# A change to a kernel

A Trainium2 kernel in raw Bass. Each change is traced through the code before it is run; then its result is given, and at the end why.

## The inputs

From the reference program:

~~~python
kernel_name = 'mk_prb_d1_jaxref_r4_24a59b'
_drawn_inputs = setup_inputs
def setup_inputs(seed: int=0):
    np.random.seed(seed)
    _w = jnp.asarray
    def _L0_attn_setup():
        import jax, jax.numpy as jnp
        import numpy as np
        H = 16
        key = jax.random.key(seed)
        ks = jax.random.split(key, 7)
        B, L, D, d = (1, 256, 256, 256 // H)
        s = 0.02
        return {'x': jax.random.normal(ks[0], (B, L, D), jnp.float32), 'Wq': jax.random.normal(ks[1], (D, D), jnp.float32) * s, 'Wk': jax.random.normal(ks[2], (D, D), jnp.float32) * s, 'Wv': jax.random.normal(ks[3], (D, D), jnp.float32) * s, 'Wo': jax.random.normal(ks[4], (D, D), jnp.float32) * s, 'gw': jax.random.normal(ks[5], (1, d), jnp.float32) * s, 'sw': jax.random.normal(ks[6], (1, d), jnp.float32) * s}
    _L0_attn_in = _L0_attn_setup()
    def _L0_ffn_setup():
        import jax, jax.numpy as jnp
        import numpy as np
        def _bitlinear(x, w_latent):
            scale = jax.lax.stop_gradient(jnp.clip(jnp.mean(jnp.abs(w_latent), axis=1, keepdims=True), 1e-05, None))
            tern = jnp.clip(jnp.round(w_latent / scale), -1.0, 1.0)
            w = w_latent + jax.lax.stop_gradient(tern - w_latent)
            return x @ (w * scale).T
        key = jax.random.key(seed)
        ks = jax.random.split(key, 6)
        dim, hidden, rank = (256, 1024, 16)
        B, S = (4, 1024)
        x = jax.random.normal(ks[0], (B, S, dim), dtype=jnp.float32)
        w_fc = 0.02 * jax.random.normal(ks[1], (hidden, dim), dtype=jnp.float32)
        w_proj = 0.02 * jax.random.normal(ks[2], (dim, hidden), dtype=jnp.float32)
        u = 0.02 * jax.random.normal(ks[3], (hidden, rank), dtype=jnp.float32)
        v = 0.02 * jax.random.normal(ks[4], (rank, dim), dtype=jnp.float32)
        fast_b = jax.random.normal(ks[5], (rank, rank), dtype=jnp.float32)
        gate = jnp.float32(0.05)
        return {'x': x, 'fast_b': fast_b, 'w_fc': w_fc, 'w_proj': w_proj, 'u': u, 'v': v, 'gate': gate}
    _L0_ffn_in = _L0_ffn_setup()
    _d = {'L0_attn_x': _L0_attn_in['x'], 'L0_attn_Wq': _L0_attn_in['Wq'], 'L0_attn_Wk': _L0_attn_in['Wk'], 'L0_attn_Wv': _L0_attn_in['Wv'], 'L0_attn_Wo': _L0_attn_in['Wo'], 'L0_attn_gw': _L0_attn_in['gw'], 'L0_attn_sw': _L0_attn_in['sw'], 'L0_ffn_fast_b': _L0_ffn_in['fast_b'], 'L0_ffn_w_fc': _L0_ffn_in['w_fc'], 'L0_ffn_w_proj': _L0_ffn_in['w_proj'], 'L0_ffn_u': _L0_ffn_in['u'], 'L0_ffn_v': _L0_ffn_in['v'], 'L0_ffn_gate': _L0_ffn_in['gate']}
    _x0 = _d['L0_attn_x']
    _d['L0_attn_x'] = jax.random.normal(jax.random.fold_in(jax.random.key(seed), 1), (8, 1024, 256), dtype=_x0.dtype)
    del _x0
    return _d
def setup_inputs(seed=0):
    import zlib
    import numpy as np
    out = dict(_drawn_inputs(seed))
    spreads = {}
    factors = {'L0_attn_Wq': 4.262,
     'L0_attn_Wk': 4.38,
     'L0_attn_Wv': 4.216,
     'L0_attn_Wo': 4.226,
     'L0_attn_gw': 8.0,
     'L0_attn_sw': 4.544,
     'L0_ffn_fast_b': 8.0,
     'L0_ffn_u': 8.0,
     'L0_ffn_v': 8.0,
     'L0_ffn_w_fc': 8.0}
    for name, (base, spread) in spreads.items():
        noise = np.random.default_rng([zlib.crc32(name.encode()), seed]).standard_normal(out[name].shape)
        drawn = base * np.exp(spread * noise) if base else spread * noise
        out[name] = jnp.asarray(drawn.astype(out[name].dtype))
    for name, factor in factors.items():
        out[name] = (out[name] * factor).astype(out[name].dtype)
    return out
~~~

## The kernel

This version passes the check below. Parts that the changes do not touch are left out, as marked.

~~~python
from contextlib import ExitStack
import numpy as np
import concourse.bass as bass
from concourse import mybir
F32 = mybir.dt.float32
F32R = mybir.dt.float32r
F16 = mybir.dt.float16
I32 = mybir.dt.int32
ALU = mybir.AluOpType
ACT = mybir.ActivationFunctionType
AX = mybir.AxisListType
P = 128
B, L, D = 8, 1024, 256
H, HD = 16, 16
HID = 1024
RANK = 16
KT = D // P
HT = HID // P
UNIT = 256
CH = UNIT // P
NU = L // UNIT
PAIRS = H // 2
LOGITS = D + RANK
# ... lines 24 to 32 stand in the diff
    return not isinstance(b, int) or 0 <= b < B
def upto(b, u, per_unit, k):
    return (b * NU + u) * per_unit + k + 1
def started(value):
    return not isinstance(value, int) or value > 0
def gated_attention_ternary_ffn(nc, x, w_qk, w_qkvz_t, wo_t, gates, low_rank, w_fc, w_proj, shapes, out):
    x_v = x.rearrange("b l d -> (b l) d").rearrange("(t c p) d -> t p c d", c=CH, p=P)
    out_v = out.rearrange("b l d -> (b l) d").rearrange("(t c p) d -> t p c d", c=CH, p=P)
    with ExitStack() as ctx:
        def sb(name, shape, dt=F32):
            return ctx.enter_context(nc.sbuf_tensor(name, shape, dt))
        def psum(name):
            return ctx.enter_context(nc.psum_tensor(name, [P, 512], F32))
        def sem(name):
            return ctx.enter_context(nc.semaphore(name))
        shapes_sb = sb("shapes_sb", [P, 3 * P + KT * H])
        ident_sb = shapes_sb[:, 0:P]
# ... lines 50 to 56 stand in the diff
        wtok_l = sb("wtok_l", [P, KT, WTOK], F32R)
        wo_stage = sb("wo_stage", [P, KT, D])
# ... lines 59 to 89 left out
        xn = sb("xn", [P, 2, CH, D])
        xt_h = sb("xt_h", [P, NU, CH, KT, P], F32R)
# ... lines 92 to 103 stand in the diff
        log_den = sb("log_den", [P, CH, H])
        before = sb("before", [P, 2, CH, H])
# ... lines 106 to 109 left out
        write = sb("write", [P, 2, CH, H])
        decay_out = sb("decay_out", [P, CH, H])
# ... lines 112 to 118 stand in the diff
        attn_h = sb("attn_h", [P, 2, CH, KT, P], F32R)
# ... lines 120 to 123 left out
        sq_l = sb("sq_l", [P, 4, 512], F32R)
# ... lines 125 to 133 stand in the diff
        rank_nat = y_both[:, 0:2].rearrange("p g c n -> p (g c n)").rearrange("p (t n) -> p t n", t=HT)
        front_a = psum("front_a")
        front_b = psum("front_b")
        score_bank = [psum("score_a"), psum("score_b")]
        attn_bank = psum("attn_bank")
# ... lines 139 to 142 left out
        z_l_done = sem("z_l_done")
        x_loaded = [sem(f"x_loaded{i}") for i in range(NU)]
        heads_loaded = sem("heads_loaded")
# ... lines 146 to 149 left out
        zeroed = sem("zeroed")
# ... lines 151 to 154 left out
        wtok_h_done = sem("wtok_h_done")
# ... lines 156 to 164 left out
        xn_done = sem("xn_done")
# ... lines 166 to 178 stand in the diff
        log_den_done = sem("log_den_done")
        before_step = sem("before_step")
        log_c_done = sem("log_c_done")
# ... lines 182 to 186 left out
        decay_t_done = sem("decay_t_done")
        v_pad_done = sem("v_pad_done")
        score_full = sem("score_full")
        mask_done = sem("mask_done")
        values_done = sem("values_done")
        attn_full = sem("attn_full")
# ... lines 193 to 210 left out
        PE_HEAD_SUM, PE_SMALL, PE_RANK = 1, 2, 3
# ... lines 212 to 217 stand in the diff
            flat = v_pad[:, par, c].rearrange("p h x -> p (h x)")[:, first * 2 * HD:(first + count) * 2 * HD]
            return flat.rearrange("p (g s e) -> p g s e", s=4, e=HD)[:, :, 0:4:3, :]
        block = ctx.enter_context(nc.Block())
        @block.sync
        def _(sp):
            def load(b, u):
                if not exists(b):
                    return
                if started(upto(b, u, 1, 0) - NU):
                    sp.wait_ge(y_out_done, upto(b, u, 1, 0) - NU)
                sp.dma_start(x_sb[:, u], x_v[b * NU + u]).then_inc(x_loaded[u], 16)
            def store(b, u):
                if not exists(b):
# ... lines 231 to 247 stand in the diff
                for u in range(NU):
# ... lines 249 to 252 left out
            for par in range(2):
                sp.wait_ge(stored[par], 16 * B * NU // 2)
        @block.gpsimd
        def _(pool):
# ... lines 257 to 278 left out
            def values_and_decay(b, u):
# ... lines 280 to 287 left out
                for c in range(CH):
                    if c == CH - 1:
                        pool.wait_ge(decay_out_done, upto(b, u, 1, 0))
                        if started(upto(b, u, FILLS, GCT) - FILLS):
                            pool.wait_ge(front_full, upto(b, u, FILLS, GCT) - FILLS)
                    val = vg[:, par, c, 0:D].rearrange("p (g s e) -> p g s e", s=2, e=HD)
                    fac = heads_bc(write[:, par, c], HD).rearrange("p (g s) e -> p g s e", s=2)
                    nc.gpsimd.tensor_tensor(v_heads(par, c, 0, H), val, fac, ALU.mult).then_inc(v_pad_done, 1)
# ... lines 296 to 298 left out
            def diagonal_state(b, u, c):
                if not exists(b):
                    return
# ... lines 302 to 308 stand in the diff
                    return
                pb, pu = unit_after(b, u, -2)
# ... lines 311 to 316 left out
                nc.gpsimd.tensor_tensor(attn_l[:, u % 2, c], attn[:, c], attn_h[:, u % 2, c].bitcast(F32),
                                        ALU.subtract).then_inc(attn_l_done, 1)
# ... lines 319 to 366 left out
        def _(act):
            def filled(b, u, fill):
                act.wait_ge(front_full, upto(b, u, FILLS, fill))
                return front_a if fill in FRONT_A else front_b
            def rstd_guess(b, u):
                if not exists(b):
                    return
                par = u % 2
                act.wait_ge(ln_ready, upto(b, u, 1, 0))
                nc.scalar.activation(log_var[:, par], var_eps[:, par], ACT.Ln).then_inc(log_var_done, 1)
                act.wait_ge(log_var_done, upto(b, u, 1, 0))
                nc.scalar.activation(guess[:, par], log_var[:, par], ACT.Exp, scale=-0.5).then_inc(guess_done, 1)
            def xt_high(b, u):
                if not exists(b):
                    return
                bank = filled(b, u, XT)
                pb, pu = unit_after(b, u, -NU)
                if exists(pb):
# ... lines 385 to 407 stand in the diff
                act.wait_ge(vg_done, upto(b, u, CH, CH - 1))
                pb, pu = unit_after(b, u, -1)
# ... lines 410 to 413 left out
            def gate_log(b, u):
# ... lines 415 to 417 left out
                pb, pu = unit_after(b, u, -1)
                if exists(pb):
# ... lines 420 to 456 stand in the diff
                act.wait_ge(log_c_done, upto(b, u, 1, 0))
# ... lines 458 to 461 left out
            def decay_transposed(b, u):
                if not exists(b):
                    return
                bank = filled(b, u, GCT)
# ... lines 466 to 470 left out
            def squares(b, u, q):
                if not exists(b):
                    return
                n = q % 2
                act.wait_ge(hid_full, upto(b, u, 4, q))
                nc.scalar.activation(relu[:, n], hid_bank[n][:], ACT.Relu).then_inc(relu_done, 1)
                if started(upto(b, u, 4, q) - 2):
                    act.wait_ge(sq_l_done, upto(b, u, 4, q) - 2)
                act.wait_ge(relu_done, upto(b, u, 4, q))
                for i in range(2):
                    half = slice(i * UNIT, (i + 1) * UNIT)
                    last = nc.scalar.activation(sq[:, n, half], relu[:, n, half], ACT.Square,
                                                scale=fc_scale[:, 0, 2 * q + i:2 * q + i + 1])
# ... lines 484 to 505 stand in the diff
                for t in range(tiles):
                    last = nc.scalar.activation(scratch[:, t], nat[:, t], ACT.Abs, accum_out=scales[:, 0, t:t + 1])
                last.then_inc(abs_sums_done, 1)
# ... lines 509 to 515 stand in the diff
                                     ACT.Copy).then_inc(ffn_taken, 1)
            def rank_high(i):
                act.wait_ge(ffn_fill, RANK_FILL[i] + 1)
                nc.scalar.activation(rank_w[:, 512 * i:512 * i + 512], score_bank[i][:],
                                     ACT.Copy).then_inc(ffn_taken, 1)
            def proj_taken(i):
                act.wait_ge(ffn_fill, PROJ_FILL[i] + 1)
                nc.scalar.activation(wproj_t[:, 2 * i:2 * i + 2, :],
                                     proj_banks[i][:].rearrange("p (t n) -> p t n", t=2),
                                     ACT.Copy).then_inc(ffn_taken, 1)
            def set_up():
# ... lines 527 to 531 left out
                act.wait_ge(abs_sums_done, 1)
# ... lines 533 to 553 stand in the diff
                fc_taken(2)
# ... lines 555 to 557 left out
            act.dma_start(qk_nat, w_qk.rearrange("w (t p) n -> p w t n", p=P)).then_inc(heads_loaded, 16)
            act.dma_start(gates_sb[:], gates.rearrange("g p t -> p g t")).then_inc(heads_loaded, 16)
            act.dma_start(fc_nat, w_fc.rearrange("(t p) n -> p t n", p=P)).then_inc(fc_loaded, 16)
            act.dma_start(pj_nat, w_proj.rearrange("(t p) n -> p t n", p=P)).then_inc(proj_loaded, 16)
# ... lines 562 to 572 left out
        def _(dve):
            steps = [0]
            def count(ins):
                steps[0] += 1
                ins.then_inc(setup_v, 1)
# ... lines 578 to 640 left out
            def set_up():
# ... lines 642 to 644 left out
                waits_for_stats(*first)
# ... lines 646 to 653 stand in the diff
# ... lines 654 to 661 left out
# ... lines 662 to 676 stand in the diff
# ... lines 677 to 735 left out
            def xt_low(b, u):
                if not exists(b):
                    return
# ... lines 739 to 756 stand in the diff
# ... lines 757 to 764 left out
            def sums_before(b, u):
                if not exists(b):
                    return
                par = u % 2
# ... lines 769 to 815 left out
            def mask(b, u, c, g):
# ... lines 817 to 825 stand in the diff
                if not exists(b):
                    return
                par = u % 2
                dve.wait_ge(attn_full, upto(b, u, CH, c))
# ... lines 830 to 865 left out
            def slot(b, u):
# ... lines 867 to 880 stand in the diff
# ... lines 881 to 907 left out
# ... lines 908 to 914 stand in the diff
# ... lines 915 to 952 left out
            def set_up():
# ... lines 954 to 974 stand in the diff
# ... lines 975 to 981 left out
            def tokens_t(b, u):
                if not exists(b):
# ... lines 984 to 1059 stand in the diff
                mm(cum, ones[:], before[:, u % 2].rearrange("p c h -> p (c h)"), start=False, stop=True)
                pe.wait_ge(z3_done, upto(b, u, 1, 0))
                for c in range(CH):
                    last = nc.tensor.transpose(front_a[:, CH * H + c * P:CH * H + c * P + P], z3[:, c], ident_sb)
                last.then_inc(front_full, 1)
# ... lines 1065 to 1071 stand in the diff
                        at = (c * KT + t) * P
                        last = nc.tensor.transpose(front_b[:, at:at + P], decay_rep[:, c, t * P:t * P + P], ident_sb)
                last.then_inc(front_full, 1)
            def scores(b, u, c, g):
# ... lines 1076 to 1088 stand in the diff
                    return
                par = u % 2
                pe.wait_ge(v_pad_done, upto(b, u, CH, c))
# ... lines 1092 to 1110 stand in the diff
                    return
                pe.wait_ge(q_t_done, upto(b, u, 1, 0))
# ... lines 1113 to 1119 stand in the diff
                if not exists(b):
                    return
                bank = hid_bank[q % 2]
                if started(upto(b, u, 4, q) - 2):
                    pe.wait_ge(relu_done, upto(b, u, 4, q) - 2)
                pe.wait_ge(z_l_done, upto(b, u, 1, 0))
                for i in range(2):
                    j = 2 * q + i
                    place = bank[:, i * UNIT:(i + 1) * UNIT]
                    for t in range(KT):
                        for part in (xt_h, xt_l):
                            mm(place, wfc_t[:, t, j * P:j * P + P], part[:, u, :, t],
                               start=(t == 0 and part is xt_h), stop=False)
                    last = mm(place, rank_w[:, j * P:j * P + P], z_stack[:, u], start=False, stop=True)
                last.then_inc(hid_full, 1)
            def projected(b, u, q):
                if not exists(b):
                    return
                if q == 0:
                    pb, pu = unit_after(b, u, -1)
                    if exists(pb):
                        pe.wait_ge(y_scaled_done, upto(pb, pu, 1, 0))
                pe.wait_ge(sq_l_done, upto(b, u, 4, q))
                for i in range(2):
                    for c in range(CH):
                        for n, part in enumerate((sq_h, sq_l)):
                            at = i * UNIT + c * P
                            last = mm(y_bank[:, c * D:(c + 1) * D], part[:, q, at:at + P], wproj_t[:, 2 * q + i],
                                      start=(q == i == c == n == 0), stop=False, skip_group_check=True)
                last.then_inc(proj_done, 1)
            def attn_projected(b, u):
                if not exists(b):
                    return
                par = u % 2
# ... lines 1154 to 1162 left out
            def slot(b, u):
# ... lines 1164 to 1197 stand in the diff
                tokens_t(*after)
# ... lines 1199 to 1246 left out
~~~

## The check

Each version is built for the chip and then run in the instruction-level simulator with its race detector on. The run must end, and the outputs must be finite and agree with the reference within bounds. A version can fail by a data race, a semaphore race, a deadlock, NaN or inf, wrong values, a read of memory that it has not written, or a refusal by the build. The simulator fills memory that was never written with NaN and refuses most reads of bytes that still belong to an earlier tile. The race detector takes semaphore waits and drains, with what follows from them, as order. Queue order serves between TensorE's matmuls and transposes, except in the row-tile case below; on another engine it does not order a compute instruction's write after an earlier compute instruction's read, whatever the distance. It also counts as data races, when nothing orders them, two engines on one PSUM bank and 32-partition quadrant, reads included; two matmuls from different row tiles of one tiling mode into one bank and quadrant; and two Pool instructions in which different Q7 cores both read or both write the same 16 partitions, the cores being counted from each operand's start partition. A wait on an engine's compute instruction covers its earlier compute instructions. Most reads of SBUF or PSUM bytes last written under another tensor's name are refused, padding included.

## Change 1, to the kernel above

~~~diff
--- before.py
+++ after.py
@@ -24,9 +24,11 @@
 VG = LOGITS + 2 * H
 WTOK = 2 * D + VG
 EPS = 1e-5
-(XT, QK0, VG0, QK1, VG1, KS0, QS0, CUM, QT, KS1, QS1, GCT) = range(12)
-FILLS = 12
-FRONT_A = (XT, VG0, VG1, CUM, QS0, QS1)
+(XT, QT, KP, VG0, KT_, VG1, CUM, GCT) = range(8)
+FILLS = 8
+FRONT_A = (XT, KP, KT_, CUM)
+PART = 4
+STACK_DMAS = 2 * PART
 def unit_after(b, u, k):
     return b + (u + k) // NU, (u + k) % NU
 def exists(b):
@@ -50,7 +52,7 @@
         causal_sb = shapes_sb[:, P:2 * P]
         same_head_sb = shapes_sb[:, 2 * P:3 * P]
         head_of_sb = shapes_sb[:, 3 * P:].rearrange("p (t h) -> p t h", t=KT)
-        ident16 = sb("ident16", [P, P], F16)
+        state_mask = sb("state_mask", [P, P])
         ones = sb("ones", [P, P])
         w_stage = sb("w_stage", [P, KT, WTOK])
         wtok_h = sb("wtok_h", [P, KT, WTOK], F32R)
@@ -92,12 +94,13 @@
         z3 = sb("z3", [P, CH, P])
         z_stack = sb("z_stack", [P, NU, CH * P], F32R)
         xt_l = sb("xt_l", [P, NU, CH, KT, P], F32R)
-        qk = sb("qk", [P, 2, CH, 2 * D])
+        k_tok = sb("k_tok", [P, 2, CH, D])
         vg = sb("vg", [P, 2, CH, VG])
-        parts = sb("parts", [P, CH, 2 * H, 4, HD], F16)
-        k_stack = sb("k_stack", [P, 2, CH, PAIRS, P], F16)
-        q_diag = sb("q_diag", [P, 2, CH, PAIRS, 2, P], F16)
-        q_t = sb("q_t", [P, 2, CH, KT, P])
+        q16 = sb("q16", [P, 2, KT, UNIT], F16)
+        k16 = sb("k16", [P, 2, KT, UNIT], F16)
+        k_stack = sb("k_stack", [P, 2, PAIRS, UNIT], F16)
+        q_diag = sb("q_diag", [P, 2, PAIRS, 2, UNIT], F16)
+        q_t = sb("q_t", [P, 2, KT, UNIT])
         exp_neg = sb("exp_neg", [P, CH, 2 * H])
         gate_den = sb("gate_den", [P, CH, H])
         write_den = sb("write_den", [P, CH, H])
@@ -112,7 +115,7 @@
         decay_rep = sb("decay_rep", [P, CH, D])
         decay_t = sb("decay_t", [P, 2, CH, KT, P])
         v_pad = sb("v_pad", [P, 2, CH, H, 2 * HD])
-        masked = sb("masked", [P, 4, 512])
+        masked = sb("masked", [P, CH, 4, 512])
         state = sb("state", [P, KT, P])
         state_diag = sb("state_diag", [P, KT, P])
         attn = sb("attn", [P, CH, KT, P])
@@ -125,9 +128,9 @@
         y_both = sb("y_both", [P, 4, CH, D])
         y_scaled, y_out = y_both[:, 0:2], y_both[:, 2:4]
         fc_nat = relu_sq[:].rearrange("p g n -> p (g n)").rearrange("p (t n) -> p t n", t=HT)
-        pj_nat = masked[:].rearrange("p g n -> p (g n)").rearrange("p (t n) -> p t n", t=KT)
+        pj_nat = masked[:, 1].rearrange("p g n -> p (g n)").rearrange("p (t n) -> p t n", t=KT)
         qk_nat = y_both[:, 0:2]
-        fc_below = k_stack[:, 1].rearrange("p c g n -> p (c g n)").rearrange("p (t n) -> p t n", t=HT)
+        fc_below = k_stack[:, 1].rearrange("p g n -> p (g n)").rearrange("p (t n) -> p t n", t=HT)
         spare = y_both[:, 2:4].rearrange("p g c n -> p (g c n)").bitcast(F16)
         fc_abs = spare.rearrange("p (t n) -> p t n", t=HT)
         pj_below = spare.rearrange("p (t n) -> p t n", t=KT)
@@ -166,13 +169,14 @@
         front_full = sem("front_full")
         xt_h_done = sem("xt_h_done")
         xt_l_done = sem("xt_l_done")
-        qk_done = sem("qk_done")
         vg_done = sem("vg_done")
-        part_h_done = sem("part_h_done")
-        part_l_done = sem("part_l_done")
-        parts_done = sem("parts_done")
-        k_stack_done = sem("k_stack_done")
-        q_diag_done = sem("q_diag_done")
+        k_tok_done = sem("k_tok_done")
+        q16_h_done = sem("q16_h_done")
+        q16_l_done = sem("q16_l_done")
+        k16_h_done = sem("k16_h_done")
+        k16_l_done = sem("k16_l_done")
+        q_stacked = [sem("q_stacked_even"), sem("q_stacked_odd")]
+        k_stacked = [sem("k_stacked_even"), sem("k_stacked_odd")]
         q_t_done = sem("q_t_done")
         exp_neg_done = sem("exp_neg_done")
         dens_done = sem("dens_done")
@@ -212,6 +216,11 @@
         fc_banks = [hid_bank[0], hid_bank[1], y_bank, attn_bank]
         proj_banks = [hid_bank[0], hid_bank[1], attn_bank, y_bank]
         FC_FILL, RANK_FILL, PROJ_FILL, SCALE_ROW_FILL, FFN_FILLS = (0, 3, 4, 5), (1, 2), (6, 7, 8, 9), 10, 11
+        def stacked_upto(b, u):
+            return (b * (NU // 2) + u // 2 + 1) * 16 * STACK_DMAS
+        def by_lane(ap, t):
+            cols = ap[:, t, 0:2 * D].rearrange("p (w g s e) -> p w g s e", g=4, s=2, e=HD)
+            return cols.rearrange("p w g s e -> p w s e g")
         def heads_bc(ap, n):
             return ap.unsqueeze(len(ap.shape)).to_broadcast([*ap.shape, n])
         def v_heads(par, c, first, count):
@@ -231,17 +240,53 @@
                     return
                 sp.wait_ge(y_out_done, upto(b, u, 1, 0))
                 sp.dma_start(out_v[b * NU + u], y_out[:, u % 2]).then_inc(stored[u % 2], 16)
+            def stack_queries(b, u):
+                if not exists(b):
+                    return
+                par = u % 2
+                sp.wait_ge(q16_l_done, upto(b, u, 1, 0))
+                pb, pu = unit_after(b, u, -2)
+                if exists(pb):
+                    sp.wait_ge(score_full, upto(pb, pu, 4 * CH, 4 * CH - 1))
+                if isinstance(b, int) and b == 0 and u < 2:
+                    sp.wait_ge(zeroed, 5)
+                for s in range(2):
+                    for n, part in enumerate((0, 1, 0, 1)):
+                        rows = slice(64 * s + HD * n, 64 * s + HD * (n + 1))
+                        sp.dma_start(q_diag[rows, par, :, s, :],
+                                     q16[64 * s:64 * s + 64, part]).then_inc(q_stacked[par], 16)
+            def stack_keys(b, u):
+                if not exists(b):
+                    return
+                par = u % 2
+                sp.wait_ge(k16_l_done, upto(b, u, 1, 0))
+                pb, pu = unit_after(b, u, -2)
+                if exists(pb):
+                    sp.wait_ge(score_full, upto(pb, pu, 4 * CH, 4 * CH - 1))
+                for s in range(2):
+                    for n, part in enumerate((0, 0, 1, 1)):
+                        rows = slice(64 * s + HD * n, 64 * s + HD * (n + 1))
+                        sp.dma_start(k_stack[rows, par],
+                                     k16[64 * s:64 * s + 64, part]).then_inc(k_stacked[par], 16)
             def slot(b, u):
+                nxt = unit_after(b, u, 1)
+                stack_queries(*nxt)
+                stack_keys(*nxt)
                 load(*unit_after(b, u, 3))
                 store(*unit_after(b, u, -1))
             load(0, 0)
             sp.dma_start(shapes_sb[:], shapes).then_inc(heads_loaded, 16)
+            for s in range(2):
+                lanes = shapes[:, 2 * P:3 * P].rearrange("(g s e) n -> s e g n", g=4, s=2)[s]
+                sp.dma_start(state_mask[64 * s:64 * s + 64, :], lanes).then_inc(heads_loaded, 16)
             sp.dma_start(w_stage[:, :, 0:2 * D + LOGITS],
                          w_qkvz_t.rearrange("(t p) n -> p t n", p=P)).then_inc(tokens_w_loaded, 16)
             sp.dma_start(low_rank_sb[:], low_rank).then_inc(tokens_w_loaded, 16)
             sp.dma_start(wo_stage[:], wo_t.rearrange("(t p) n -> p t n", p=P)).then_inc(wo_loaded, 16)
             load(0, 1)
             load(0, 2)
+            stack_queries(0, 0)
+            stack_keys(0, 0)
             for u in range(NU):
                 slot(0, u)
             with sp.Fori(1, B - 1) as b:
@@ -302,7 +347,7 @@
                 pool.wait_ge(state_done, upto(b, u, CH, c))
                 if (u, c) != (NU - 1, CH - 1):
                     nc.gpsimd.tensor_tensor(state_diag[:], state[:],
-                                            same_head_sb.unsqueeze(1).to_broadcast([P, KT, P]),
+                                            state_mask[:].unsqueeze(1).to_broadcast([P, KT, P]),
                                             ALU.mult).then_inc(state_diag_done, 1)
             def attn_parts(b, u, c):
                 if not exists(b):
@@ -385,23 +430,46 @@
                     act.wait_ge(hid_full, upto(pb, pu, 4, 3))
                 nc.scalar.activation(xt_h[:, u], bank[:].rearrange("p (c t n) -> p c t n", c=CH, t=KT),
                                      ACT.Copy).then_inc(xt_h_done, 1)
-            def projected(b, u, c):
-                if not exists(b):
-                    return
-                par = u % 2
-                bank = filled(b, u, [QK0, QK1][c])
+            def query_t(b, u):
+                if not exists(b):
+                    return
+                bank = filled(b, u, QT)
+                pb, pu = unit_after(b, u, -1)
+                if exists(pb):
+                    act.wait_ge(q_stacked[1 - u % 2], stacked_upto(pb, pu))
+                nc.scalar.activation(q16[:, 0], bank[:].rearrange("p (t n) -> p t n", t=KT),
+                                     ACT.Copy).then_inc(q16_h_done, 1)
                 pb, pu = unit_after(b, u, -2)
                 if exists(pb):
                     act.wait_ge(attn_full, upto(pb, pu, CH, CH - 1))
+                nc.scalar.activation(q_t[:, u % 2], bank[:].rearrange("p (t n) -> p t n", t=KT),
+                                     ACT.Copy).then_inc(q_t_done, 1)
+            def keys(b, u):
+                if not exists(b):
+                    return
+                bank = filled(b, u, KP)
+                pb, pu = unit_after(b, u, -2)
+                if exists(pb):
+                    act.wait_ge(attn_full, upto(pb, pu, CH, CH - 1))
+                nc.scalar.activation(k_tok[:, u % 2], bank[:].rearrange("p (c n) -> p c n", c=CH),
+                                     ACT.Copy).then_inc(k_tok_done, 1)
+            def keys_high(b, u):
+                if not exists(b):
+                    return
+                bank = filled(b, u, KT_)
+                pb, pu = unit_after(b, u, -1)
+                if exists(pb):
+                    act.wait_ge(k_stacked[1 - u % 2], stacked_upto(pb, pu))
+                nc.scalar.activation(k16[:, 0], bank[:].rearrange("p (t n) -> p t n", t=KT),
+                                     ACT.Copy).then_inc(k16_h_done, 1)
+            def values_gates(b, u, c):
+                if not exists(b):
+                    return
+                bank = filled(b, u, [VG0, VG1][c])
+                pb, pu = unit_after(b, u, -2)
+                if exists(pb):
                     act.wait_ge(v_pad_done, upto(pb, pu, CH, CH - 1))
-                nc.scalar.activation(qk[:, par, c], bank[:], ACT.Copy).then_inc(qk_done, 1)
-                pb, pu = unit_after(b, u, -1)
-                if exists(pb):
-                    act.wait_ge(front_full, upto(pb, pu, FILLS, QS1))
-                nc.scalar.activation(parts[:, c, :, 0, :], bank[:].rearrange("p (h e) -> p h e", e=HD),
-                                     ACT.Copy).then_inc(part_h_done, 1)
-                bank = filled(b, u, [VG0, VG1][c])
-                nc.scalar.activation(vg[:, par, c], bank[:, 0:VG], ACT.Copy).then_inc(vg_done, 1)
+                nc.scalar.activation(vg[:, u % 2, c], bank[:, 0:VG], ACT.Copy).then_inc(vg_done, 1)
             def gate_exp(b, u):
                 if not exists(b):
                     return
@@ -420,37 +488,11 @@
                     act.wait_ge(front_full, upto(pb, pu, FILLS, CUM))
                     act.wait_ge(before_step, upto(pb, pu, 2, 1))
                 nc.scalar.activation(log_den[:], gate_den[:], ACT.Ln).then_inc(log_den_done, 1)
-            def keys_stacked(b, u, c):
-                if not exists(b):
-                    return
-                bank = filled(b, u, [KS0, KS1][c])
-                pb, pu = unit_after(b, u, -2)
-                if exists(pb):
-                    act.wait_ge(score_full, upto(pb, pu, 4 * CH, 4 * CH - 1))
-                nc.scalar.activation(k_stack[:, u % 2, c], bank[:].bitcast(F16).rearrange("p (g n) -> p g n", g=PAIRS),
-                                     ACT.Copy).then_inc(k_stack_done, 1)
-            def queries_stacked(b, u, c):
-                if not exists(b):
-                    return
-                bank = filled(b, u, [QS0, QS1][c])
-                if isinstance(b, int) and b == 0 and u < 2:
-                    act.wait_ge(zeroed, 5)
-                for half in range(2):
-                    rows = slice(64 * half, 64 * half + 64)
-                    nc.scalar.activation(q_diag[rows, u % 2, c, :, half, :],
-                                         bank[rows].bitcast(F16).rearrange("p (g n) -> p g n", g=PAIRS),
-                                         ACT.Copy).then_inc(q_diag_done, 1)
             def z_high(b, u):
                 if not exists(b):
                     return
                 bank = filled(b, u, CUM)
                 nc.scalar.activation(z_stack[:, u], bank[:, CH * H:CH * H + CH * P], ACT.Copy).then_inc(z_h_done, 1)
-            def query_t(b, u):
-                if not exists(b):
-                    return
-                bank = filled(b, u, QT)
-                nc.scalar.activation(q_t[:, u % 2], bank[:].rearrange("p (c t n) -> p c t n", c=CH, t=KT),
-                                     ACT.Copy).then_inc(q_t_done, 1)
             def decay_exp(b, u):
                 if not exists(b):
                     return
@@ -484,22 +526,20 @@
                 last.then_inc(sq_done, 1)
             def slot(b, u):
                 nxt, prev, after = unit_after(b, u, 1), unit_after(b, u, -1), unit_after(b, u, 2)
-                projected(*nxt, 0)
+                query_t(*nxt)
+                keys(*nxt)
                 squares(*prev, 0)
-                projected(*nxt, 1)
+                values_gates(*nxt, 0)
+                squares(*prev, 1)
+                keys_high(*nxt)
+                values_gates(*nxt, 1)
                 gate_exp(*nxt)
-                keys_stacked(*nxt, 0)
                 gate_log(*nxt)
-                queries_stacked(*nxt, 0)
-                squares(*prev, 1)
                 squares(*prev, 2)
                 rstd_guess(*after)
                 decay_exp(*nxt)
                 z_high(*nxt)
-                query_t(*nxt)
                 squares(*prev, 3)
-                keys_stacked(*nxt, 1)
-                queries_stacked(*nxt, 1)
                 decay_transposed(*nxt)
                 xt_high(*after)
             def abs_sums(nat, tiles, scales, scratch):
@@ -509,7 +549,10 @@
             def token_weights_high():
                 for t in range(KT):
                     act.wait_ge(setup_v, V_W_STAGE - KT + 1 + t)
-                    nc.scalar.activation(wtok_h[:, t], w_stage[:, t], ACT.Copy).then_inc(wtok_h_done, 1)
+                    nc.scalar.activation(wtok_h[:, t, 0:2 * D].rearrange("p (w s e g) -> p w s e g", s=2, e=HD, g=4),
+                                         by_lane(w_stage, t), ACT.Copy)
+                    nc.scalar.activation(wtok_h[:, t, 2 * D:], w_stage[:, t, 2 * D:],
+                                         ACT.Copy).then_inc(wtok_h_done, 1)
             def fc_taken(i):
                 act.wait_ge(ffn_fill, FC_FILL[i] + 1)
                 nc.scalar.activation(wfc_t[:, i // 2, 512 * (i % 2):512 * (i % 2) + 512], fc_banks[i][:],
@@ -533,21 +576,19 @@
                 abs_sums(pj_nat, KT, pj_scale, pj_below)
                 xt_high(*first)
                 token_weights_high()
-                projected(*first, 0)
-                projected(*first, 1)
+                query_t(*first)
+                keys(*first)
+                values_gates(*first, 0)
+                keys_high(*first)
+                values_gates(*first, 1)
                 gate_exp(*first)
-                keys_stacked(*first, 0)
                 gate_log(*first)
-                queries_stacked(*first, 0)
                 fc_taken(0)
                 rstd_guess(*second)
                 decay_exp(*first)
                 z_high(*first)
-                query_t(*first)
                 rank_high(0)
                 rank_high(1)
-                keys_stacked(*first, 1)
-                queries_stacked(*first, 1)
                 fc_taken(1)
                 decay_transposed(*first)
                 xt_high(*second)
@@ -646,8 +687,7 @@
                 moments_of(*first)
                 scalars_of(*first)
                 refine_rstd(*first)
-                dve.wait_ge(heads_loaded, 16 * 3)
-                nc.vector.tensor_copy(ident16[:], ident_sb)
+                dve.wait_ge(heads_loaded, 16 * 5)
                 head_scales()
                 dve.wait_ge(abs_sums_done, 1)
                 scales_of(fc_scale, D)
@@ -662,15 +702,20 @@
                 xt_low(*first)
                 for t in range(KT):
                     dve.wait_ge(wtok_h_done, t + 1)
-                    count(nc.vector.tensor_tensor(wtok_l[:, t], w_stage[:, t], wtok_h[:, t].bitcast(F32), ALU.subtract))
+                    lanes = "p (w s e g) -> p w s e g"
+                    nc.vector.tensor_tensor(wtok_l[:, t, 0:2 * D].rearrange(lanes, s=2, e=HD, g=4), by_lane(w_stage, t),
+                                            wtok_h[:, t, 0:2 * D].bitcast(F32).rearrange(lanes, s=2, e=HD, g=4),
+                                            ALU.subtract)
+                    count(nc.vector.tensor_tensor(wtok_l[:, t, 2 * D:], w_stage[:, t, 2 * D:],
+                                                  wtok_h[:, t, 2 * D:].bitcast(F32), ALU.subtract))
                 assert steps[0] == V_WTOK
                 rank_weights()
-                qk_parts(*first, 0)
+                queries_low(*first)
+                keys_low(*first)
                 dve.wait_ge(below_done, 1)
                 ternary(fc_nat, HT, fc_scale, fc_below)
                 assert steps[0] == V_FC_TERNARY
                 dens(*first)
-                qk_parts(*first, 1)
                 sums_before(*first)
                 stats_of(*second)
                 waits_for_stats(*second)
@@ -739,18 +784,19 @@
                 dve.wait_ge(xt_h_done, upto(b, u, 1, 0))
                 nc.vector.tensor_tensor(xt_l[:, u], front_a[:].rearrange("p (c t n) -> p c t n", c=CH, t=KT),
                                         xt_h[:, u].bitcast(F32), ALU.subtract).then_inc(xt_l_done, 1)
-            def qk_parts(b, u, c):
-                if not exists(b):
-                    return
-                src = qk[:, u % 2, c].rearrange("p (h e) -> p h e", e=HD)
-                dve.wait_ge(part_h_done, upto(b, u, CH, c))
-                nc.vector.tensor_tensor(parts[:, c, :, 2, :], src, parts[:, c, :, 0, :],
-                                        ALU.subtract).then_inc(part_l_done, 1)
-                dve.wait_ge(part_l_done, upto(b, u, CH, c))
-                q, k = parts[:, c, 0:H], parts[:, c, H:2 * H]
-                nc.vector.tensor_copy(q[:, :, 1::2, :], q[:, :, 0::2, :])
-                nc.vector.tensor_copy(k[:, :, 3, :], k[:, :, 0, :])
-                nc.vector.tensor_copy(k[:, :, 1, :], k[:, :, 2, :]).then_inc(parts_done, 1)
+            def queries_low(b, u):
+                if not exists(b):
+                    return
+                dve.wait_ge(q16_h_done, upto(b, u, 1, 0))
+                dve.wait_ge(q_t_done, upto(b, u, 1, 0))
+                nc.vector.tensor_tensor(q16[:, 1], front_b[:].rearrange("p (t n) -> p t n", t=KT), q16[:, 0],
+                                        ALU.subtract).then_inc(q16_l_done, 1)
+            def keys_low(b, u):
+                if not exists(b):
+                    return
+                dve.wait_ge(k16_h_done, upto(b, u, 1, 0))
+                nc.vector.tensor_tensor(k16[:, 1], front_a[:].rearrange("p (t n) -> p t n", t=KT), k16[:, 0],
+                                        ALU.subtract).then_inc(k16_l_done, 1)
             def dens(b, u):
                 if not exists(b):
                     return
@@ -817,9 +863,9 @@
                 if not exists(b):
                     return
                 dve.wait_ge(score_full, upto(b, u, 4 * CH, 4 * c + g))
-                if started(upto(b, u, 2 * CH, 2 * c + g // 2) - 2):
-                    dve.wait_ge(values_done, upto(b, u, 2 * CH, 2 * c + g // 2) - 2)
-                nc.vector.tensor_tensor(masked[:, g].rearrange("p (h n) -> p h n", h=4),
+                if started(upto(b, u, CH, c) - CH):
+                    dve.wait_ge(values_done, upto(b, u, CH, c) - CH)
+                nc.vector.tensor_tensor(masked[:, c, g].rearrange("p (h n) -> p h n", h=4),
                                         score_bank[g % 2][:].rearrange("p (h n) -> p h n", h=4),
                                         causal_sb.unsqueeze(1).to_broadcast([P, 4, P]), ALU.mult).then_inc(mask_done, 1)
             def chunk_out(b, u, c):
@@ -867,14 +913,14 @@
                 nxt, prev, after = unit_after(b, u, 1), unit_after(b, u, -1), unit_after(b, u, 2)
                 mask(b, u, 0, 0)
                 mask(b, u, 0, 1)
+                queries_low(*nxt)
                 mask(b, u, 0, 2)
                 mask(b, u, 0, 3)
-                qk_parts(*nxt, 0)
                 stats_of(*after)
                 split_squares(*prev, 0)
-                qk_parts(*nxt, 1)
+                keys_low(*nxt)
+                chunk_out(b, u, 0)
                 dens(*nxt)
-                chunk_out(b, u, 0)
                 waits_for_stats(*after)
                 mask(b, u, 1, 0)
                 moments_of(*after)
@@ -908,7 +954,7 @@
         def _(pe):
             mm = nc.tensor.matmul
             def head_products():
-                pe.wait_ge(heads_loaded, 16 * 3)
+                pe.wait_ge(heads_loaded, 16 * 5)
                 pe.wait_ge(setup_v, V_ROW_MAX)
                 mm(score_bank[0][:, 0:2 * KT], same_head_sb, row_max[:].rearrange("p w t -> p (w t)"),
                    start=True, stop=True).then_inc(setup_pe, 1)
@@ -954,21 +1000,19 @@
                 first, second = (0, 0), (0, 1)
                 head_products()
                 pe.wait_ge(setup_v, V_WTOK)
-                project(*first, 0)
-                project(*first, 1)
-                stack_keys(*first, 0)
-                stack_queries(*first, 0)
+                queries_t(*first)
+                keys(*first)
+                values_gates(*first, 0)
+                keys_t(*first)
+                values_gates(*first, 1)
                 pe.wait_ge(setup_v, V_FC_TERNARY)
                 fc_weights(0)
                 rank_weights(0)
                 rank_weights(1)
                 fc_weights(1)
                 cumulate(*first)
-                queries_t(*first)
                 fc_weights(2)
                 fc_weights(3)
-                stack_keys(*first, 1)
-                stack_queries(*first, 1)
                 decay_rows(*first)
                 tokens_t(*second)
                 pe.wait_ge(setup_v, V_PJ_TERNARY)
@@ -984,76 +1028,65 @@
                     return
                 pb, pu = unit_after(b, u, -1)
                 if exists(pb):
-                    pe.wait_ge(q_diag_done, upto(pb, pu, 2 * CH, 3))
+                    pe.wait_ge(log_c_done, upto(pb, pu, 1, 0))
+                    pe.wait_ge(z_l_done, upto(pb, pu, 1, 0))
                 for c in range(CH):
                     pe.wait_ge(xn_done, upto(b, u, CH, c))
                     for t in range(KT):
                         at = (c * KT + t) * P
                         last = nc.tensor.transpose(front_a[:, at:at + P], xn[:, u % 2, c, t * P:t * P + P], ident_sb)
                 last.then_inc(front_full, 1)
-            def token_product(bank, u, c, cols, width):
+            def token_product(place, u, c, cols, width, first, final):
                 n = 0
                 for t in range(KT):
                     for lhs, rhs in ((xt_h, wtok_h), (xt_h, wtok_l), (xt_l, wtok_h)):
-                        last = mm(bank[:, 0:width], lhs[:, u, c, t], rhs[:, t, cols:cols + width],
-                                  start=(n == 0), stop=(n == 3 * KT - 1))
+                        last = mm(place, lhs[:, u, c, t], rhs[:, t, cols:cols + width],
+                                  start=(first and n == 0), stop=(final and n == 3 * KT - 1), skip_group_check=True)
                         n += 1
                 return last
-            def project(b, u, c):
+            def queries_t(b, u):
                 if not exists(b):
                     return
                 pe.wait_ge(xt_l_done, upto(b, u, 1, 0))
+                pb, pu = unit_after(b, u, -1)
+                if exists(pb):
+                    pe.wait_ge(decay_t_done, upto(pb, pu, 1, 0))
+                for o in range(KT):
+                    n = 0
+                    for t in range(KT):
+                        for w, xs in ((wtok_h, xt_h), (wtok_l, xt_h), (wtok_h, xt_l)):
+                            last = mm(front_b[:, o * UNIT:(o + 1) * UNIT], w[:, t, o * P:o * P + P], xs[:, u, :, t],
+                                      start=(o == n == 0), stop=(n == 3 * KT - 1), skip_group_check=True)
+                            n += 1
+                last.then_inc(front_full, 1)
+            def keys(b, u):
+                if not exists(b):
+                    return
+                pe.wait_ge(xt_l_done, upto(b, u, 1, 0))
+                for c in range(CH):
+                    last = token_product(front_a[:, c * D:(c + 1) * D], u, c, D, D, c == 0, True)
+                last.then_inc(front_full, 1)
+            def values_gates(b, u, c):
+                if not exists(b):
+                    return
                 if c == 0:
-                    pb, pu = unit_after(b, u, -1)
-                    if exists(pb):
-                        pe.wait_ge(decay_t_done, upto(pb, pu, 1, 0))
+                    pe.wait_ge(q16_l_done, upto(b, u, 1, 0))
                 else:
-                    pe.wait_ge(part_h_done, upto(b, u, CH, 0))
-                token_product(front_b, u, c, 0, 2 * D).then_inc(front_full, 1)
-                if c == 1:
                     pe.wait_ge(vg_done, upto(b, u, CH, 0))
-                token_product(front_a, u, c, 2 * D, VG).then_inc(front_full, 1)
-            def stack_keys(b, u, c):
-                if not exists(b):
-                    return
-                bank = front_b[:].bitcast(F16)
-                pe.wait_ge(parts_done, upto(b, u, CH, c))
-                if c == 0:
-                    pe.wait_ge(part_h_done, upto(b, u, CH, 1))
-                else:
-                    pe.wait_ge(q_t_done, upto(b, u, 1, 0))
-                for g in range(PAIRS):
-                    last = nc.tensor.transpose(bank[:, g * P:g * P + P],
-                                               parts[:, c, H + 2 * g:H + 2 * g + 2].rearrange("p h s e -> p (h s e)"),
-                                               ident16[:])
-                last.then_inc(front_full, 1)
-            def stack_queries(b, u, c):
-                if not exists(b):
-                    return
-                bank = front_a[:].bitcast(F16)
-                if c == 0:
-                    pe.wait_ge(vg_done, upto(b, u, CH, 1))
-                else:
-                    pe.wait_ge(log_c_done, upto(b, u, 1, 0))
-                    pe.wait_ge(z_l_done, upto(b, u, 1, 0))
-                for g in range(PAIRS):
-                    last = nc.tensor.transpose(bank[:, g * P:g * P + P],
-                                               parts[:, c, 2 * g:2 * g + 2].rearrange("p h s e -> p (h s e)"),
-                                               ident16[:])
-                last.then_inc(front_full, 1)
-            def queries_t(b, u):
-                if not exists(b):
-                    return
-                pe.wait_ge(k_stack_done, upto(b, u, CH, 0))
-                for c in range(CH):
-                    for t in range(KT):
-                        at = (c * KT + t) * P
-                        last = nc.tensor.transpose(front_b[:, at:at + P], qk[:, u % 2, c, t * P:t * P + P], ident_sb)
+                token_product(front_b[:, 0:VG], u, c, 2 * D, VG, True, True).then_inc(front_full, 1)
+            def keys_t(b, u):
+                if not exists(b):
+                    return
+                pe.wait_ge(k_tok_done, upto(b, u, 1, 0))
+                for t in range(KT):
+                    for c in range(CH):
+                        at = t * UNIT + c * P
+                        last = nc.tensor.transpose(front_a[:, at:at + P], k_tok[:, u % 2, c, t * P:t * P + P], ident_sb)
                 last.then_inc(front_full, 1)
             def cumulate(b, u):
                 if not exists(b):
                     return
-                pe.wait_ge(q_diag_done, upto(b, u, 2 * CH, 1))
+                pe.wait_ge(k16_l_done, upto(b, u, 1, 0))
                 pe.wait_ge(before_step, upto(b, u, 2, 0))
                 cum = front_a[:, 0:CH * H]
                 mm(cum, causal_sb, log_den[:].rearrange("p c h -> p (c h)"), start=True, stop=False)
@@ -1065,7 +1098,7 @@
             def decay_rows(b, u):
                 if not exists(b):
                     return
-                pe.wait_ge(k_stack_done, upto(b, u, CH, 1))
+                pe.wait_ge(vg_done, upto(b, u, CH, 1))
                 pe.wait_ge(decay_rep_done, upto(b, u, 1, 0))
                 for c in range(CH):
                     for t in range(KT):
@@ -1076,13 +1109,15 @@
                 if not exists(b):
                     return
                 par = u % 2
-                pe.wait_ge(k_stack_done, upto(b, u, CH, c))
-                pe.wait_ge(q_diag_done, upto(b, u, 2 * CH, 2 * c + 1))
+                if (c, g) == (0, 0):
+                    pe.wait_ge(q_stacked[par], stacked_upto(b, u))
+                    pe.wait_ge(k_stacked[par], stacked_upto(b, u))
                 if started(upto(b, u, 4 * CH, 4 * c + g) - 2):
                     pe.wait_ge(mask_done, upto(b, u, 4 * CH, 4 * c + g) - 2)
                 for i in range(2):
-                    last = mm(score_bank[g % 2][:, i * 2 * P:(i + 1) * 2 * P], k_stack[:, par, c, 2 * g + i],
-                              q_diag[:, par, c, 2 * g + i].rearrange("p s n -> p (s n)"), start=True, stop=True)
+                    last = mm(score_bank[g % 2][:, i * 2 * P:(i + 1) * 2 * P],
+                              k_stack[:, par, 2 * g + i, c * P:(c + 1) * P],
+                              q_diag[:, par, 2 * g + i, :, c * P:(c + 1) * P], start=True, stop=True)
                 last.then_inc(score_full, 1)
             def state_update(b, u, c):
                 if not exists(b):
@@ -1092,19 +1127,22 @@
                 if started(upto(b, u, CH, c) - 1):
                     pe.wait_ge(attn_done, upto(b, u, CH, c) - 1)
                 for t in range(KT):
-                    mm(attn_bank[:, (2 + t) * P:(3 + t) * P], qk[:, par, c, D + t * P:D + t * P + P],
+                    mm(attn_bank[:, (2 + t) * P:(3 + t) * P], k_tok[:, par, c, t * P:t * P + P],
                        v_heads(par, c, t * H // KT, H // KT), start=(t == 0), stop=False, skip_group_check=True)
-            def values(b, u, c, half):
+            def values(b, u, c):
                 if not exists(b):
                     return
                 par = u % 2
-                pe.wait_ge(mask_done, upto(b, u, 4 * CH, 4 * c + 2 * half + 1))
-                for odd in range(2):
-                    for q in range(4):
-                        h = 2 * q + odd
-                        last = mm(attn_bank[32 * q:32 * q + 32, half * P:half * P + P], v_pad[:, par, c, 8 * half + h],
-                                  masked[:, 2 * half + h // 4, (h % 4) * P:(h % 4 + 1) * P],
-                                  start=False, stop=False, skip_group_check=True)
+                pe.wait_ge(mask_done, upto(b, u, 4 * CH, 4 * c + 3))
+                for half in range(KT):
+                    for odd in range(2):
+                        for q in range(4):
+                            pair = KT * q + half
+                            at = (pair % 2 * 2 + odd) * P
+                            last = mm(attn_bank[32 * q:32 * q + 32, half * P:half * P + P],
+                                      v_pad[:, par, c, 8 * half + 2 * q + odd],
+                                      masked[:, c, pair // 2, at:at + P],
+                                      start=False, stop=False, skip_group_check=True)
                 last.then_inc(values_done, 1)
             def carried(b, u, c):
                 if not exists(b):
@@ -1113,7 +1151,7 @@
                 if started(upto(b, u, CH, c) - 1):
                     pe.wait_ge(state_diag_done, upto(b, u, CH, c) - 1)
                 for t in range(KT):
-                    last = mm(attn_bank[:, t * P:t * P + P], state_diag[:, t], q_t[:, u % 2, c, t],
+                    last = mm(attn_bank[:, t * P:t * P + P], state_diag[:, t], q_t[:, u % 2, t, c * P:(c + 1) * P],
                               start=False, stop=True, skip_group_check=True)
                 last.then_inc(attn_full, 1)
             def hidden(b, u, q):
@@ -1164,34 +1202,30 @@
                 nxt, prev, after = unit_after(b, u, 1), unit_after(b, u, -1), unit_after(b, u, 2)
                 scores(b, u, 0, 0)
                 scores(b, u, 0, 1)
-                project(*nxt, 0)
+                queries_t(*nxt)
                 scores(b, u, 0, 2)
+                keys(*nxt)
                 scores(b, u, 0, 3)
                 hidden(*prev, 0)
+                values_gates(*nxt, 0)
+                keys_t(*nxt)
                 state_update(b, u, 0)
-                values(b, u, 0, 0)
-                project(*nxt, 1)
-                values(b, u, 0, 1)
+                values(b, u, 0)
+                hidden(*prev, 1)
                 carried(b, u, 0)
-                stack_keys(*nxt, 0)
-                stack_queries(*nxt, 0)
-                hidden(*prev, 1)
+                values_gates(*nxt, 1)
                 scores(b, u, 1, 0)
                 scores(b, u, 1, 1)
                 projected(*prev, 0)
                 hidden(*prev, 2)
                 scores(b, u, 1, 2)
                 scores(b, u, 1, 3)
+                projected(*prev, 1)
+                cumulate(*nxt)
+                hidden(*prev, 3)
                 state_update(b, u, 1)
-                cumulate(*nxt)
-                queries_t(*nxt)
-                values(b, u, 1, 0)
-                hidden(*prev, 3)
-                projected(*prev, 1)
-                stack_keys(*nxt, 1)
-                values(b, u, 1, 1)
+                values(b, u, 1)
                 carried(b, u, 1)
-                stack_queries(*nxt, 1)
                 projected(*prev, 2)
                 decay_rows(*nxt)
                 projected(*prev, 3)
~~~

### Trace

1. Hunks in order.
- Fills: 8 per unit, XT, QT, KP, VG0, KT_, VG1, CUM, GCT; `front_a` holds XT, KP, KT_, CUM; `STACK_DMAS` = 8.
- `ident16` becomes `state_mask`.
- New `k_tok`, `q16`, `k16`; reshaped `k_stack`, `q_diag`, `q_t`; `masked` gains a CH dim; `pj_nat` = `masked[:, 1]`; `fc_below` still aliases `k_stack[:, 1]`.
- New semaphores, `q_stacked`/`k_stacked` per parity; `stacked_upto`, `by_lane`.
- SP: stacking DMAs, `state_mask` loads, set-up calls.
- Pool: mask operand.
- ACT: `query_t`, `keys`, `keys_high`, `values_gates`, slot, permuted `wtok_h`.
- DVE: `heads_loaded` 80, permuted `wtok_l`, `queries_low`, `keys_low`, `mask` wait, slot.
- PE: `heads_loaded` 80, new fills, `scores`, `values`, `carried`, slot.

2. Counts. PE slot order is QT(front_b), KP(a), VG0(b), KT_(a), VG1(b), CUM(a), GCT(b), then XT(a) of the unit after; this matches indices 1..7, 0. `heads_loaded`: shapes, two mask loads, `qk_nat`, `gates_sb` = 5 × 16 = 80, the full total. `values_done` is now one per chunk; `mask(0,1,0,g)` waits 3 − 2 = 1, values(0,0,0), the last reader of `masked[:, 0]`. `stacked_upto`: (0,0) 128, (0,1) 128, (0,2) 256, (7,3) 16 × 128 = 2048; eight DMAs of 16 per unit per parity. The next batch on that parity waits `score_full` of unit −2, which follows PE's wait for the earlier total, so no mixed count arises.

3. Layout. `by_lane` puts original column (g,s,e) of a 256-wide matrix at s·128 + e·4... with g=4, s=2, e=16 the product is 128, so w = 4 blocks of 128 (Q0, Q1, K0, K1). Within a block, original column g·32 + s·16 + e moves to s·64 + e·4 + g. `q16[p, part, o, token]` has p = (s,e,g). DMA source `q16[64s:64s+64, part]` runs (e, g, o, token); destination runs (e, pair, token) with pair = 2g + o, 16384 elements both sides. Head = 8o + 2g + s. In `values`, pair = KT·q + half and `v_pad` head 8·half + 2q + odd agree. Scores group g, i gives pair 2g+i at columns i·256 + s·128, and `at = (pair % 2 * 2 + odd) * P` in `masked[:, c, pair // 2]` matches. Parts (0,1,0,1) against (0,0,1,1) give hh, lh, hl, ll. `state_mask` row (s,e,g) takes same-head row (g,s,e), matching the permuted `k_tok` columns and `q_t` rows. The source and destination shapes differ ([64,2,256] to [16,8,256]); the Trainium skill, page "DMA: Bandwidth & Descriptors", picks the engine count from a divisor of both slowest dims, 16 here, so unequal dims are a described case. Whether the builder accepts them is not printed.

4. front_b. QT write waits `decay_t_done` of the previous unit. ACT reads it twice; DVE `queries_low` waits `q16_h_done` and `q_t_done`, so the readers do not overlap. VG0 waits `q16_l_done`; VG1 waits `vg_done` chunk 0; GCT waits `vg_done` chunk 1. `start=(o == n == 0)` clears the bank's bits, and o=1 overwrites on disjoint columns.

5. front_a. KP waits `xt_l_done`; KT_ waits `k_tok_done`; `keys_low` waits `k16_h_done`; CUM waits `k16_l_done`; XT waits `log_c_done` and `z_l_done` of unit −1. Each fill follows its last reader.

6. `q16`, `k16` reuse. ACT's write of part 0 waits the previous unit's stacking DMAs; DVE's part 1 follows through `q16_h_done`/`k16_h_done`. `q_t` and `k_tok` writes wait `attn_full` of unit −2, covering `carried` and `state_update` on PE. PE `state_update` reads `k_tok` after `keys_t` waited `k_tok_done`. `vg` writes wait `v_pad_done` of unit −2; DVE `decays` of that unit precedes Pool's `write` use in lines left out.

7. The alias `fc_below` = `k_stack[:, 1]`. Pool writes it (`below_done`, lines left out); DVE reads it in `ternary(fc_nat, HT, fc_scale, fc_below)`. First new writer: SP `stack_keys(0,1)`, which waits only `k16_l_done` ≥ 2; unit −2 does not exist. `keys_low(0,1)` sits in DVE slot(0,0), after DVE's set-up, so the wait covers `ternary`, and the Pool write through `below_done`. Closed. `stack_keys(0,0)` targets parity 0, unaliased.

8. `pj_nat` = `masked[:, 1]`: first mask into it is mask(0,0,1,0), after scores that follow `pe.wait_ge(setup_v, V_PJ_TERNARY)` and the PE set-up transposes. Could a mask overtake PE's read of `pj_nat`? It waits `score_full`, a later PE instruction, which covers them.

9. `q_diag` zeroing. SP waits `zeroed` ≥ 5 for units (0,0), (0,1), the same constant the removed ACT code used. The memsets stand in lines left out (319 to 366); a whole-tensor or per-parity memset fits the new shape, the size being unchanged at 8192 elements.

10. Neighbours without waits. `token_weights_high` has two ACT instructions on disjoint columns, the increment on the second covering the first; DVE's pair likewise, with `steps` unchanged. Operand dims: `p w s e g` is four free dims as written; `s` (step 16) and `e` (16 elements of step 1) merge, which leaves three. The output is F32R with a contiguous view; the input is strided. `queries_low` has one PSUM input and one SBUF F16 input, legal.

11. Removed waits. `queries_t` used to follow `cumulate`; `carried` still waits `q_t_done`. Old `tokens_t` waited `q_diag_done`. `attn_bank`: `state_update` waits `attn_done` of the previous chunk; `chunk_out` waits `attn_full`. `values` writes different column tiles from one row tile. Old `decay_rows`, `cumulate` waits keep `decay_rep_done`, `before_step`. `z_stack`, `log_den` waits are unchanged.

12. Deadlock, slot(0,0). SP set-up: `stack_queries(0,0)` blocks after all loads are issued; it needs DVE `queries_low`, which needs ACT `query_t`, PE QT, `V_WTOK`; none waits on later SP work. In DVE set-up `keys_low` precedes `ternary`; PE's `keys_t` and VG1 precede `wait V_FC_TERNARY`; ACT `keys_high` precedes `fc_taken`. Steady: SP stacks for nxt wait `score_full` of unit u−1, done a slot earlier, and `k16_l_done` of nxt, from DVE slot u. `store(u−1)` follows; Pool's `y_out` writes wait earlier stores. DVE `keys_low(nxt)` needs PE `keys_t`, behind `hidden(prev,0)` and VG0 (needs `queries_low`, earlier in DVE). `split_squares(prev,0)` needs ACT `squares(prev,0)`, after `keys`, fine. ACT `squares(prev,1)` precedes `keys_high` and needs PE `hidden(prev,1)`, which comes after `state_update(b,u,0)` and `values(b,u,0)`. These need masks (0,0..3), earlier in DVE, `attn_done` of the previous chunk, from the previous DVE slot, and `v_pad_done` of unit u, from Pool's earlier work. `hidden(prev,1)` waits `relu_done` q−2 and `z_l_done`, both old. `squares(prev,1)` waits `sq_l_done` two back, old. So `keys_high`, then `keys_low`, then `chunk_out` after `carried` proceed. `cumulate(nxt)` needs `before_step`, from `dens`, `gate_log`, after VG1, which PE issues earlier. `projected(prev,1)` precedes it and needs `split_squares(prev,1)`, whose place in DVE's slot is left out. No cycle appears in the printed lines.

13. Space. Removed: `qk` 8 KiB, `parts` 8 KiB, `ident16` 256 B. Added: `k_tok` 4 KiB, `q16` and `k16` 4 KiB together, `masked` +8 KiB, `state_mask` 512 B. Net +256 B.

14. Weighing. No printed line shows an unordered access, a mismatched count or a wrong index. The riskiest new access is the SP write into `k_stack[:, 1]` over `fc_below`, closed by `sp.wait_ge(k16_l_done, ...)`. The residual risks are a build refusal of the partition-reshaping DMAs and the unseen zeroing and DVE slot order. The forecast is a pass.

Verdict before the run: it passes the check (chance of passing: 62 in 100).

### Result

The version passed the check. It also gave the right result on a Trainium2 chip.

## Why change 1 passed

A near version failed with a data race:

~~~text
PsumBankConflict: PSUM bank conflict (core 0): DVE READ(front_b) and the earlier Activation READ(front_b) both use PSUM bank 1, partitions 0-31, and nothing orders them: the earlier instruction is Activation instruction #23 and engine DVE is only synchronized with Activation instructions through #22.
Prior Instruction I-962 : ACT Activation out=[dt.float32@q_t_set:[[1024, 128], [1, 512]]] in=[dt.float32@front_b_set:[[512, 128], [1, 512]], 0, 1, 0] func=ActivationFunctionType.Copy  update:S[q_t_done]++1
[cut]
~~~

From that version to this one:

~~~diff
--- before.py
+++ after.py
@@ -538,6 +538,6 @@
                 squares(*prev, 2)
                 rstd_guess(*after)
+                decay_exp(*nxt)
                 z_high(*nxt)
-                decay_exp(*nxt)
                 squares(*prev, 3)
                 decay_transposed(*nxt)
@@ -586,6 +586,6 @@
                 fc_taken(0)
                 rstd_guess(*second)
+                decay_exp(*first)
                 z_high(*first)
-                decay_exp(*first)
                 rank_high(0)
                 rank_high(1)
@@ -789,4 +789,5 @@
                     return
                 dve.wait_ge(q16_h_done, upto(b, u, 1, 0))
+                dve.wait_ge(q_t_done, upto(b, u, 1, 0))
                 nc.vector.tensor_tensor(q16[:, 1], front_b[:].rearrange("p (t n) -> p t n", t=KT), q16[:, 0],
                                         ALU.subtract).then_inc(q16_l_done, 1)
@@ -1071,5 +1072,4 @@
                 if c == 0:
                     pe.wait_ge(q16_l_done, upto(b, u, 1, 0))
-                    pe.wait_ge(q_t_done, upto(b, u, 1, 0))
                 else:
                     pe.wait_ge(vg_done, upto(b, u, CH, 0))
~~~

The new QT fill of `front_b` has three readers: two ACT copies in `query_t` (into `q16[:, 0]`, then into `q_t[:, u % 2]`) and the DVE subtract in `queries_low`. The deciding rule stands in the check's text and in the Trainium skill, page "PSUM — Partial Sum Buffer": two engines on one bank and quadrant collide even when both only read, and colliding reads mostly return wrong data on trn2.

`q16_h_done` is raised by the first ACT copy, so a wait on it leaves the second copy free to overlap the DVE read. `dve.wait_ge(q_t_done, upto(b, u, 1, 0))` puts the DVE read behind both.

The near version lacked that line, and its message names the pair: the earlier access is I-962, the copy into `q_t` that updates `q_t_done`, Activation #23, while DVE was synchronized only through #22, likely the `q16` copy. Its `q_t_done` wait sat on PE in `values_gates`, where it guarded the VG0 overwrite but ordered nothing between the two readers. PE can drop it here: `q16_l_done` now follows `q_t_done` through DVE. The diff also moves `decay_exp` ahead of `z_high`, the order of the kernel before the change; `z_high` reads `front_a`, so that move is no part of the reported pair.

The kernel before the change had no such pair on `front_b`: `qk_parts` read `qk` and `parts` in SBUF, and the printed `front_b` readers were all on ACT.

The trace in hindsight. The forecast was right. Step 4 decided it, quoting both waits in `queries_low`; step 14 ranked the `fc_below` alias above it.

Step 3: "16384 elements both sides" is false; each DMA moves 64 × 2 × 256 = 16 × 8 × 256 = 32768. Its first placement, "s·128 + e·4...", is wrong too; the step's next sentences replace it with the right one, s·64 + e·4 + g.

Step 11: "`queries_t` used to follow `cumulate`" is true, but its removed waits went unlisted.

Step 12: "after all loads are issued" is false; `stack_queries(0,0)` follows only the set-up loads, and `load(0, 3)` is issued in `slot(0, 0)`, after the stacking waits.

Steps 5 (`z_l_done` reader), 6, 7, 9 and 12 rested on left-out lines; step 9's "fits the new shape" was a guess. The result settles the build's acceptance of the partition-reshaping DMAs, the `q_diag` zeroing and the unseen DVE slot order, and the chip run gave right values.

To carry over. When a change gives one PSUM fill readers on two engines, check that the second engine's read is ordered after the first engine's last read of that bank and quadrant, for instance by a wait on that read's semaphore or on a later compute instruction of the first engine. A wait on an earlier read, or one placed on the bank's next writer, does not separate the readers.
